# A change to a kernel

A Trainium2 kernel in raw Bass. Each change is traced through the code before it is run; then its result is given, and at the end why.

## The inputs

From the reference program:

~~~python
kernel_name = 'mk_adaln_ffn_d4_seqx_r8_717b09'
~~~

The reference program's inputs, by name, type and shape:

~~~text
x: float32 [64, 32, 512]
cond_128: float32 [64, 128]
fside_S_0: float32 [32]
L0_cond_weight: float32 [32, 8, 9]
L0_cond_c_weight: float32 [32, 128]
L0_ffn_lora_A: float32 [8, 16, 512]
L0_ffn_lora_B: float32 [8, 512, 16]
L0_ffn_W: float32 [512, 512]
L0_ffn_bias: float32 [512]
L0_ffn_lora_weights: float32 [8]
L1_cond_W0: float32 [128, 128]
L1_cond_b0: float32 [128]
L1_cond_W1: float32 [128, 128]
L1_cond_b1: float32 [128]
L1_cond_W2: float32 [128, 8]
L1_cond_b2: float32 [8]
L1_cond_weight: float32 [8, 32, 32, 1]
L1_cond_bias_k: float32 [8, 32]
L1_ffn_W_base: float32 [512, 512]
L1_ffn_b_base: float32 [512]
L1_ffn_W_router: float32 [8, 512]
L1_ffn_b_router: float32 [8]
L1_ffn_lora_A: float32 [8, 512, 16]
L1_ffn_lora_B: float32 [8, 16, 512]
L2_cond_W0: float32 [128, 128]
L2_cond_b0: float32 [128]
L2_cond_W1: float32 [128, 128]
L2_cond_b1: float32 [128]
L2_cond_W2: float32 [128, 8]
L2_cond_b2: float32 [8]
L2_cond_weight: float32 [8, 32, 32, 1]
L2_cond_bias_k: float32 [8, 32]
L2_ffn_gate_w: float32 [513, 3]
L2_ffn_gate_b: float32 [3]
L2_ffn_w1: float32 [3, 512, 512]
L2_ffn_b1: float32 [3, 512]
L2_ffn_w2: float32 [3, 512, 512]
L2_ffn_b2: float32 [3, 512]
L3_cond_W0: float32 [128, 128]
L3_cond_b0: float32 [128]
L3_cond_W1: float32 [128, 128]
L3_cond_b1: float32 [128]
L3_cond_W2: float32 [128, 8]
L3_cond_b2: float32 [8]
L3_cond_weight: float32 [8, 32, 32, 1]
L3_cond_bias_k: float32 [8, 32]
L3_ffn_weight: float32 [512, 512]
L3_ffn_weight_scale: float32 [1]
L3_ffn_bias: float32 [512]
~~~

## The kernel

This version passes the check below. Parts that the changes do not touch are left out, as marked.

~~~python
from contextlib import ExitStack
import concourse.bass as bass
from concourse import mybir
F32 = mybir.dt.float32
F32R = mybir.dt.float32r
ALU = mybir.AluOpType
ACT = mybir.ActivationFunctionType
AX = mybir.AxisListType
P = 128
B, S, D = 64, 32, 512
ROWS = B * S
TB = P // S
TILES = ROWS // P
GT = 2
GROUPS = TILES // GT
GR = GT * P
C = D // P
KM = 8
E1, R1 = 8, 16
E2 = 3
VIS = int(S * 0.3)
PH = 4
HALF = D // 2
WA, WB = HALF + E1 * R1, HALF + E1
GM = 72
GK = 64
L1W = C * (WA + WB) + D
L1PIECE = -(-L1W // (GROUPS - 2))
SPLIT = 96
AGG = S * S + S
CONST_IN = 4
WARM_UP = 7
PAIRS = (GROUPS - 2) // 2
FIRST = 2
# ... lines 35 to 37 left out
    def __init__(self, L, i, j):
        self.L, self.i, self.j = L, i, j
        self.g = 2 * i + j
        self.tiles = 2 * GROUPS * L + GT * self.g
        self.outs = {0: 2 * self.g, 1: 2 * GROUPS + 2 * self.g, 2: 4 * GROUPS + EV2 * self.g,
                     3: (4 + EV2) * GROUPS + 2 * self.g}[L]
    def later(self, by):
        i, j = self.i + (self.j + by) // 2, (self.j + by) % 2
        if isinstance(i, int) and i >= GROUPS // 2:
            return Group(self.L + 1, i - GROUPS // 2, j) if self.L < 3 else None
        return Group(self.L, i, j)
    def rows(self, tt):
        return GT * self.g + tt
    def x_count(self, tt):
        return self.outs + (EV2 - 2 if self.L == 2 else 0) + tt + 1 + FIRST
def build(nc, t):
    out_v = t["out"].rearrange("(g t p) d -> g p t d", t=GT, p=P)
    x_v = t["x"].rearrange("(g t p) d -> g p t d", t=GT, p=P)
    mix_d = nc.dram_tensor("mix_scratch", [3, B, S * S], F32, kind="Internal").ap()
    rowbias_d = nc.dram_tensor("rowbias_scratch", [4, ROWS], F32, kind="Internal").ap()
    with ExitStack() as ctx:
        def sb(name, shape, dt=F32, where=None):
            return (where or ctx).enter_context(nc.sbuf_tensor(name, shape, dt))
        def sem(name):
            return ctx.enter_context(nc.semaphore(name))
# ... lines 63 to 68 left out
        gw = sb("gate_split", [P, C, GM], F32R)
        b2s = sb("b2_split", [SPLIT, D], F32R)
# ... lines 71 to 91 left out
        gate_raw = small[:, tail_at + 2:].rearrange("p (c e) -> p c e", c=C)
# ... lines 93 to 105 left out
        ps = [ctx.enter_context(nc.psum_tensor(f"bank{k}", [P, D], F32)) for k in range(8)]
        OUT = (2, 4)
        SIDE = (3, 5)
        net0_in, nets_in, conv_in, lora_in, kern_in, ident_in = (sem("net0_in"), sem("nets_in"), sem("conv_in"), sem("lora_in"),
                                                                 sem("kern_in"), sem("ident_in"))
        const_in, phase_in = sem("const_in"), sem("phase_in")
        stage_in = [sem(f"stage_in{k}") for k in range(2)]
        rowbias_in = [sem(f"rowbias_in{k}") for k in range(2)]
        mix_in = [sem(f"mix_in{k}") for k in range(2)]
        x_in = [sem(f"x_in{k}") for k in range(2)]
        biasrow_in = sem("biasrow_in")
        ctx_out, agg_out = sem("ctx_out"), sem("agg_out")
        y_out = [sem(f"y_out{k}") for k in range(2)]
        net_mm, agg_mm, lora_mm, cond_mm = sem("net_mm"), sem("agg_mm"), sem("lora_mm"), sem("cond_mm")
# ... lines 120 to 122 left out
        bias_mm, bias_new = sem("bias_mm"), sem("bias_new")
        net_act, w_hi, small_hi, c_hi, xs_copy = (sem("net_act"), sem("w_hi"), sem("small_hi"), sem("c_hi"),
                                                  sem("xs_copy"))
        kern_hi, kern_lo = sem("kern_hi"), sem("kern_lo")
        agg_act, ht_hi, act_f, act_hi = sem("agg_act"), sem("ht_hi"), sem("act_f"), sem("act_hi")
        gate_exp, coeft_copy = sem("gate_exp"), sem("coeft_copy")
        net_dve, agg_dve, chain, w_sum, w_lo = sem("net_dve"), sem("agg_dve"), sem("chain"), sem("w_sum"), sem("w_lo")
        c_sum, hs_done, ht_lo, abs_done = sem("c_sum"), sem("hs_done"), sem("ht_lo"), sem("abs_done")
        logit_done, gate_sub, top_done, coef_done, x_new = (sem("logit_done"), sem("gate_sub"), sem("top_done"),
                                                            sem("coef_done"), sem("x_new"))
        ones_set, zeroed, c_lo, xb_done, act_lo = sem("ones_set"), sem("zeroed"), sem("c_lo"), sem("xb_done"), sem("act_lo")
        def halves(src, h, l):
            return [(src[:, 2 * k:2 * k + 2, :], 2, D, h[:, 2 * k:2 * k + 2, 0:D], l[:, 2 * k:2 * k + 2, 0:D])
                    for k in range(2)]
        flat = "p (c n) -> p c n"
        setup_pieces = halves(t["w0T"], w0h, w0l)
        N_L0 = len(setup_pieces)
        N_W1 = N_L0 + 2 * (GROUPS - 2)
        N_E1, N_E0, N_E2, N_L3 = N_W1 + 2, N_W1 + 4, N_W1 + 6, N_W1 + 8
        def staged(n, piece):
            return stage[n % 2][:, 0:piece[1] * piece[2]].rearrange(flat, c=piece[1])
        def load_piece(sp, n, par, piece):
            if not isinstance(n, int) or n >= 2:
                sp.wait_ge(w_lo, n - 1)
            sp.dma_start(staged(par, piece), piece[0]).then_inc(stage_in[par], 16)
        def split_hi(act, n, par, nth, piece, scaled=False):
            act.wait_ge(stage_in[par], 16 * nth)
            act.activation(piece[3], staged(par, piece), ACT.Copy,
                           scale=wscale if scaled else 1.0).then_inc(w_hi, 1)
        def split_lo(dve, n, par, piece, scaled=False):
            dve.wait_ge(w_hi, n + 1)
            if scaled:
                dve.scalar_tensor_tensor(out=piece[4], in0=staged(par, piece), scalar=wscale,
                                         in1=piece[3].bitcast(F32), op0=ALU.mult,
                                         op1=ALU.subtract).then_inc(w_lo, 1)
            else:
                dve.tensor_tensor(piece[4], staged(par, piece), piece[3].bitcast(F32),
                                  ALU.subtract).then_inc(w_lo, 1)
        def cond_view(bank):
            return ps[bank][:, :].rearrange(flat, c=C)
        THREE = ((0, 1), (0, 0), (1, 0))
        STEPS = [(a, w, c) for a, w in THREE for c in range(C)]
        def cond(pe, G, tt, first=False):
# ... lines 166 to 182 left out
        def x_tile(tt):
            return xs[:, TB * tt:TB * (tt + 1), :].rearrange("p b m -> p (b m)")[:, 0:D]
        def cond_ready(pe, G, tt, k):
            if k == 0:
                pe.wait_ge(c_hi, G.tiles + tt + 1)
            if STEPS[k][0] == 1 and STEPS[k][2] == 0:
                pe.wait_ge(c_lo, G.tiles + tt + 1)
        def out_free(pe, n):
            pe.wait_ge(x_new, n)
        def dense(pe, G, tt, wh, wl):
            out_free(pe, G.outs + tt + 1)
            for k, (a, w, c) in enumerate(STEPS):
                cond_ready(pe, G, tt, k)
                mm = pe.matmul(ps[OUT[tt]][:, :], (ch, cl)[a][G.j][:, c, tt * P:(tt + 1) * P],
                               (wh, wl)[w][:, c, 0:D], start=(k == 0), stop=(k == len(STEPS) - 1))
            mm.then_inc(out_mm, 1)
        def l1_main(pe, G, tt, steps=range(len(STEPS))):
            if steps[0] == 0:
                out_free(pe, G.outs + tt + 1)
            for k in steps:
                a, w, c = STEPS[k]
                cond_ready(pe, G, tt, k)
                for bank, lo, hi in ((OUT[tt], 0, WA), (SIDE[tt], WA, WA + WB)):
                    mm = pe.matmul(ps[bank][:, 0:hi - lo], (ch, cl)[a][G.j][:, c, tt * P:(tt + 1) * P],
                                   (l1h, l1l)[w][:, c, lo:hi], start=(k == 0), stop=(k == len(STEPS) - 1))
            if steps[-1] == len(STEPS) - 1:
                mm.then_inc(main_mm, 1)
        def l1_turn(pe, G, tt):
            pe.wait_ge(hs_done, GT * G.g + tt + 1)
            pe.transpose(ps[6 + tt][:, 0:P], hs[:, tt, :], ident[:, :]).then_inc(ht_mm, 1)
        def l1_adapt(pe, G, tt):
            pe.wait_ge(ht_lo, GT * G.g + tt + 1)
            for a, w in THREE:
                for bank, lo in ((OUT[tt], 0), (SIDE[tt], HALF)):
                    mm = pe.matmul(ps[bank][:, 0:HALF], (hth, htl)[a][:, tt, :], (lbh, lbl)[w][:, lo:lo + HALF],
                                   start=False, stop=True, skip_group_check=True)
            mm.then_inc(out_mm, 1)
        def gate_logits(pe, G):
            pe.wait_ge(c_lo, G.tiles + GT)
            for c in range(C):
                for w in (1, 0):
                    pe.matmul(ps[6][0:GM, 0:GR], gw[:, c, :], (ch, cl)[w][G.j][:, c, :],
                              start=(c == 0 and w == 1), stop=(c == C - 1 and w == 0))
            pe.wait_ge(abs_done, GT * (G.g + 1))
            pe.matmul(ps[6][:, GR:GR + 2 * GT * TB], ones[:, :], absum[:, :, :].rearrange("p k b -> p (k b)"),
                      start=True, stop=True).then_inc(gate_mm, 1)
        def gate_turn(pe, G):
            pe.wait_ge(logit_done, G.g + 1)
            for tt in range(GT):
                mm = pe.matmul(ps[7][:, 4 * tt:4 * tt + E2], gl[:, 1, tt * P:(tt + 1) * P], gate_sum,
                               start=True, stop=True)
            mm.then_inc(gatet_mm, 1)
        def gate_top(pe, G):
            pe.wait_ge(top_done, G.g + 1)
            pe.matmul(ps[6][:, 0:2 * GT * E2], token0[:, :], top[:, :, :, :].rearrange("p k t e -> p (k t e)"),
                      start=True, stop=True).then_inc(top_mm, 1)
        def coef_turn(pe, G):
            pe.wait_ge(coef_done, G.g + 1)
            for tt in range(GT):
                mm = pe.transpose(ps[7][0:SPLIT, tt * P:(tt + 1) * P], coef96[:, tt, :], ident[:, :])
            mm.then_inc(coeft_mm, 1)
        def expert_in(pe, G, e):
            for k in range(2):
                n = 2 * E2 * G.g + 2 * e + k + 1
                pe.wait_ge(act_f, n)
                for f in (2 * k, 2 * k + 1):
                    for c in range(C):
                        for a, w in THREE:
                            mm = pe.matmul(ps[SIDE[k]][:, (f % 2) * GR:(f % 2 + 1) * GR],
                                           (w1h, w1l)[a][:, e, c, f * P:(f + 1) * P], (ch, cl)[w][G.j][:, c, :],
                                           start=(c == 0 and (a, w) == THREE[0]),
                                           stop=(c == C - 1 and (a, w) == THREE[-1]))
                mm.then_inc(pre_mm, 1)
# ... lines 256 to 268 left out
        def expert_bias(pe, G):
            pe.wait_ge(coeft_copy, G.g + 1)
            for tt in range(GT):
                pe.matmul(ps[6 + tt][:, :], coefT[:, tt * P:(tt + 1) * P], b2s[:, :],
                          start=True, stop=True).then_inc(bias_mm, 1)
        def cond_hi(act, G, tt):
            act.wait_ge(c_sum, G.tiles + tt + 1)
            act.activation(ch[G.j][:, :, tt * P:(tt + 1) * P], cf[:, tt, :, :], ACT.Copy).then_inc(c_hi, 1)
        def copy_x(act, G, tt, before):
            act.wait_ge(cond_mm, before.tiles + tt + 1)
            act.wait_ge(x_new, Group(G.L - 1, G.i, G.j).x_count(tt))
            act.activation(x_tile(tt), x[:, G.rows(tt), :], ACT.Copy).then_inc(xs_copy, 1)
        def ahead_act(act, G, tiles=range(GT)):
            n1, n2 = G.later(1), G.later(2)
            for tt in tiles:
                if n1:
                    cond_hi(act, n1, tt)
                if n2 and n2.L:
                    copy_x(act, n2, tt, n1)
        def expert_act(act, G, e):
            buf = (3 * G.j + e) % 2
            for k in range(2):
# ... lines 291 to 299 left out
                act.wait_ge(act_f, n + FIRST)
                act.activation(ah[buf][:, 2 * k:2 * k + 2, :], af[:, k, :, :], ACT.Copy).then_inc(act_hi, 1)
        def linker(dve, base):
            n = [0]
            def link(ins):
                n[0] += 1
                ins.then_inc(chain, 1)
                dve.wait_ge(chain, base + n[0])
            return link, n
        def cond_sum(dve, G, tt, first=False):
            dve.wait_ge(rowbias_in[G.j], 16 * (GROUPS // 2 * G.L + G.i + 1))
            dve.wait_ge(cond_mm, G.tiles + tt + 1)
            if not first:
                dve.wait_ge(c_lo, G.tiles + tt + 1 - GT)
            dve.tensor_tensor(cf[:, tt, :, :], cond_view(tt),
                              rowbias[G.j][:, tt * P:(tt + 1) * P].unsqueeze(1).to_broadcast([P, C, P]),
                              ALU.add).then_inc(c_sum, 1)
            if G.L == 2:
                dve.wait_ge(c_sum, G.tiles + tt + 1)
                v = cf[:, tt, :, :].rearrange("p c (b r) -> p b c r", b=TB)
                for k, (lo, hi) in enumerate(((0, VIS), (VIS, S))):
                    r = dve.tensor_reduce(absum[:, k, tt * TB:(tt + 1) * TB], v[:, :, :, lo:hi], AX.XY, ALU.add,
                                          apply_absolute_value=True)
                r.then_inc(abs_done, 1)
        def ahead_dve(dve, G):
            n1 = G.later(1)
            if n1:
                for tt in range(GT):
                    cond_sum(dve, n1, tt)
        def add_out(dve, G, tt):
            dve.wait_ge(xb_done, GROUPS * min(G.L, 2) + G.g + 1)
            dve.wait_ge(out_mm, G.outs + tt + 1)
            row = x[:, G.rows(tt), :]
            if G.L == 1:
                dve.tensor_tensor(row[:, 0:HALF], ps[OUT[tt]][:, 0:HALF], row[:, 0:HALF], ALU.add)
                dve.tensor_tensor(row[:, HALF:D], ps[SIDE[tt]][:, 0:HALF], row[:, HALF:D], ALU.add)\
                   .then_inc(x_new, 1)
            else:
                dve.tensor_tensor(row, ps[OUT[tt]][:, :], row, ALU.add).then_inc(x_new, 1)
        def add_expert(dve, G, e, tt):
            n = G.outs + 2 * e + tt + 1
            dve.wait_ge(out_mm, n)
            if e == 1:
                dve.wait_ge(bias_new, GT * (G.g + 1))
            else:
                dve.wait_ge(x_new, n)
            row = x[:, G.rows(tt), :]
            dve.scalar_tensor_tensor(out=row, in0=ps[OUT[tt]][:, :], scalar=coef[:, tt, e:e + 1], in1=row,
                                     op0=ALU.mult, op1=ALU.add).then_inc(x_new, 1)
        def add_expert_bias(dve, G):
            for tt in range(GT):
                dve.wait_ge(bias_mm, GT * G.g + tt + 1)
                dve.wait_ge(x_new, G.outs + tt + 1 + FIRST)
                row = x[:, G.rows(tt), :]
                dve.tensor_tensor(row, ps[6 + tt][:, :], row, ALU.add).then_inc(bias_new, 1)
        def router(dve, G, tt, link):
# ... lines 356 to 368 left out
            link(dve.tensor_scalar(tau, total, -1.0, inv, ALU.add, ALU.mult))
            link(dve.tensor_scalar(w, z, tau, 0.0, ALU.subtract, ALU.max))
            dve.tensor_tensor(hs[:, tt, :].rearrange("p (e r) -> p e r", e=E1),
                              ps[OUT[tt]][:, HALF:WA].rearrange("p (e r) -> p e r", e=E1),
                              w.unsqueeze(2).to_broadcast([P, E1, R1]), ALU.mult).then_inc(hs_done, 1)
        def turned_lo(dve, G, tt):
            dve.wait_ge(ht_hi, GT * G.g + tt + 1)
            dve.tensor_tensor(htl[:, tt, :], ps[6 + tt][:, 0:P], hth[:, tt, :].bitcast(F32), ALU.subtract)\
               .then_inc(ht_lo, 1)
        def gate_ratio(dve, G, link):
# ... lines 379 to 390 left out
        def wide(v):
            return v.unsqueeze(2).to_broadcast([P, GT, E2])
        def gate_softmax(dve, G, link):
            dve.wait_ge(gatet_mm, G.g + 1)
            logits = ps[7][:, 0:4 * GT].rearrange("p (t e) -> p t e", t=GT)[:, :, 0:E2]
            link(dve.tensor_reduce(g1[:, 0, :], logits, AX.X, ALU.max))
            dve.tensor_tensor(g3[:, 0, :, :], logits, wide(g1[:, 0, :]), ALU.subtract).then_inc(gate_sub, 1)
            dve.wait_ge(gate_exp, G.g + 1)
            link(dve.tensor_reduce(g1[:, 1, :], g3[:, 1, :, :], AX.X, ALU.add))
# ... lines 400 to 409 left out
            dve.tensor_tensor(g3[:, 3, :, 0], g1[:, 6, :], g1[:, 7, :], ALU.add)
            dve.tensor_tensor(g1[:, 10, :], g1[:, 8, :], g1[:, 6, :], ALU.subtract)
            link(dve.tensor_tensor(g1[:, 11, :], g1[:, 7, :], g1[:, 8, :], ALU.add))
            dve.tensor_scalar(g3[:, 3, :, 1], g1[:, 10, :], 1.0, None, ALU.add)
# ... lines 414 to 422 left out
        def gate_coef(dve, G, link):
            dve.wait_ge(top_mm, G.g + 1)
            ranked = ps[6][:, 0:2 * GT * E2].rearrange("p (k t e) -> p k t e", k=2, t=GT)
            dve.tensor_tensor(g3[:, 4, :, :], ranked[:, 0, :, :], wide(g1[:, 0, :]), ALU.mult)
            link(dve.tensor_tensor(g3[:, 5, :, :], ranked[:, 1, :, :], wide(g1[:, 1, :]), ALU.mult))
            link(dve.tensor_tensor(coef[:, :, :], g3[:, 4, :, :], g3[:, 5, :, :], ALU.add))
            dve.tensor_copy(coef96[:, :, 0:E2].bitcast(F32R), coef[:, :, :])
            link(dve.tensor_copy(coef96[:, :, 32:32 + E2].bitcast(F32R), coef[:, :, :]))
            dve.tensor_tensor(coef96[:, :, 64:64 + E2], coef[:, :, :], coef96[:, :, 32:32 + E2], ALU.subtract)\
               .then_inc(coef_done, 1)
        def cond_lo(pool, G, tt):
            pool.wait_ge(c_hi, G.tiles + tt + 1)
            pool.tensor_tensor(cl[G.j][:, :, tt * P:(tt + 1) * P], cf[:, tt, :, :],
                               ch[G.j][:, :, tt * P:(tt + 1) * P].bitcast(F32), ALU.subtract).then_inc(c_lo, 1)
        def add_bias(pool, G):
            if G.L == 0:
                pool.wait_ge(x_in[G.j], 16 * (G.i + 1))
            else:
                pool.wait_ge(xs_copy, G.tiles - 2 * GROUPS + GT)
            rows = x[:, bass.ds(G.rows(0), GT), :]
            pool.tensor_tensor(rows, rows, biasrow[:, :].unsqueeze(1).to_broadcast([P, GT, D]), ALU.add)\
                .then_inc(xb_done, 1)
        def ahead_pool(pool, G):
            n1 = G.later(1)
            if n1:
                for tt in range(GT):
                    cond_lo(pool, n1, tt)
        def load_rowbias(sp, G):
            src = rowbias_d[G.L].rearrange("(g a r) -> g a r", a=1, r=GR)
            src = src[bass.ds(G.g, 1), :, :].rearrange("g a r -> (g a) r").to_broadcast([P, GR])
            sp.dma_start(rowbias[G.j][:, :], src).then_inc(rowbias_in[G.j], 16)
        def load_mix(sp, G):
            src = mix_d[G.L - 1].rearrange("(g t b) (i o) -> g b i t o", t=GT, b=TB, i=S)
            for b in range(TB):
                sp.dma_start(mix[G.j][b * S:(b + 1) * S, :, b * S:(b + 1) * S],
                             src[bass.ds(G.g, 1), b].rearrange("g i t o -> (g i) t o")).then_inc(mix_in[G.j], 16)
        def load_x(sp, G):
            sp.dma_start(x[:, bass.ds(G.rows(0), GT), :],
                         x_v[bass.ds(G.g, 1)].rearrange("g p t d -> (g p) t d")).then_inc(x_in[G.j], 16)
        def load_phases(sp, G):
            src = t["phases"].rearrange("p (g b) m -> g p b m", g=GROUPS)
            sp.dma_start(xs[:, :, 1:1 + P], src[bass.ds(G.g, 1)].rearrange("g p b m -> (g p) b m"))\
              .then_inc(phase_in, 16)
        def store_y(sp, G):
            for tt in range(GT):
                sp.wait_ge(x_new, G.x_count(tt))
                sp.dma_start(out_v[bass.ds(G.g, 1)][:, :, tt, :].rearrange("g p d -> (g p) d"),
                             x[:, G.rows(tt), :]).then_inc(y_out[tt], 16)
        def prefetch(sp, G):
            n1, n2 = G.later(1), G.later(2)
            sp.wait_ge(cond_mm, G.tiles + GT)
            if n2 and n2.L:
                load_mix(sp, n2)
            if n2:
                sp.wait_ge(c_sum, G.tiles + GT)
                load_rowbias(sp, n2)
            if n2 and n2.L == 0:
                sp.wait_ge(x_in[G.j], 16 * (G.i + 1))
                load_x(sp, n2)
                sp.wait_ge(cond_mm, n1.tiles + GT)
                load_phases(sp, n2)
        def layer(eng, L, step):
            if L == 2:
                for j in range(2):
                    step(Group(L, 0, j))
            with eng.Fori(1 if L == 2 else 0, PAIRS) as i:
                for j in range(2):
                    step(Group(L, i, j))
            for j in range(2):
                step(Group(L, PAIRS, j))
        def first_of(G):
            return isinstance(G.i, int) and G.g == 0
        G0 = Group(0, 0, 0)
        with ExitStack() as tmp:
            NETS = (("condT", B), ("cwT", S), ("netb", 2 * 3), ("netw", 2 * 3 * P), ("netw2", 3 * KM))
            NET0 = B + S + 2 * 3 + 3 * P
            netpack = sb("net_pack", [P, sum(w for _, w in NETS)], where=tmp)
            at = [0]
            def part(width):
                at[0] += width
                return netpack[:, at[0] - width:at[0]]
# ... lines 504 to 506 left out
            netw2 = netw2.rearrange("p (l n) -> p l n", l=3)
            rows64 = sb("rows64", [B, S + 3 * KM], where=tmp)
            fside, netb2 = rows64[:, 0:S], rows64[:, S:]
            kern = sb("mix_kernels", [SPLIT, 3 * AGG], where=tmp)
            kern_split = sb("mix_kernels_split", [SPLIT, 3, AGG], F32R, where=tmp)
            hid = sb("net_hidden", [P, 2, 3, B], where=tmp)
            att = sb("att", [B, 4, 3, KM], where=tmp)
            attm = sb("att_stat", [B, 3, 3], where=tmp)
            att_split = sb("att_split", [B, 3, SPLIT], where=tmp)
            attT = sb("att_t", [SPLIT, 3, B], F32R, where=tmp)
            agg = x[0:B, TILES - 7:TILES, :].rearrange("b t d -> b (t d)")[:, 0:3 * AGG]
            agg = agg.rearrange("b (l n) -> b l n", l=3)
            ctx0 = sb("ctx0", [B, S], where=tmp)
            lora = sb("lora0", [P, 2 * D + 1], where=tmp)
            lbs = sb("lora_b0_scaled", [P, D], where=tmp)
            b2raw = sb("b2_raw", [SPLIT, D], where=tmp)
            AGG_BANKS, BIAS_BANK = ((4, 5), (2, 6), (7, 3)), 2
            def store_mixed(sp, L):
                sp.wait_ge(agg_act, L + 1)
                sp.wait_ge(agg_dve, L + 2)
                sp.dma_start(mix_d[L], agg[:, L, 0:S * S]).then_inc(agg_out, 16)
                sp.dma_start(rowbias_d[L + 1].rearrange("(b o) -> b o", o=S), agg[:, L, S * S:AGG])\
                  .then_inc(agg_out, 16)
            def setup_sync(sp):
                sp.dma_start(netpack[:, 0:NET0], t["netpack"][:, 0:NET0]).then_inc(net0_in, 16)
                sp.dma_start(conv_w[:, :, :], t["conv_w"]).then_inc(conv_in, 16)
                sp.wait_ge(zeroed, 1)
                load_phases(sp, G0)
                sp.dma_start(rows64[:, :], t["rows64"].to_broadcast([B, S + 3 * KM])).then_inc(nets_in, 16)
                sp.dma_start(netpack[:, NET0:], t["netpack"][:, NET0:]).then_inc(nets_in, 16)
                sp.dma_start(lora[:, :], t["lora0"]).then_inc(lora_in, 16)
                sp.dma_start(ident[:, :], t["ident"]).then_inc(ident_in, 16)
                for n in range(2):
                    load_piece(sp, n, n, setup_pieces[n])
                sp.wait_ge(net_dve, 1)
                sp.dma_start(rowbias_d[0].rearrange("(b o) -> b o", o=S), ctx0[:, :]).then_inc(ctx_out, 16)
                sp.wait_ge(zeroed, 3)
                for k in range(3):
                    sp.dma_start(kern[32 * k:32 * k + KM, :], t["kern"]).then_inc(kern_in, 16)
                sp.dma_start(small[:, :], t["small"]).then_inc(const_in, 16)
                sp.dma_start(b2raw[:, :], t["b2"]).then_inc(const_in, 16)
                sp.dma_start(wide_row[:, :], t["wide_row"].to_broadcast([P, E1 + 1])).then_inc(const_in, 16)
                sp.dma_start(token0[:, :], t["token0"]).then_inc(const_in, 16)
                sp.wait_ge(ctx_out, 16)
                for j in range(2):
                    load_rowbias(sp, Group(0, 0, j))
                sp.wait_ge(cond_mm, GT)
                load_phases(sp, Group(0, 0, 1))
                sp.dma_start(biasrow[:, :], t["bias0"].to_broadcast([P, D])).then_inc(biasrow_in, 16)
                for j in range(2):
                    load_x(sp, Group(0, 0, j))
                for L in range(3):
                    store_mixed(sp, L)
            def setup_gpsimd(pool):
                pool.memset(ones[:, :], 1.0).then_inc(ones_set, 1)
                pool.memset(xs[:, :, :], 0.0).then_inc(zeroed, 1)
                pool.memset(att_split[:, :, :], 0.0).then_inc(zeroed, 1)
                pool.memset(kern[:, :], 0.0).then_inc(zeroed, 1)
                pool.memset(gw[:, :, :].bitcast(F32), 0.0).then_inc(zeroed, 1)
                for k in range(FIRST):
                    pool.memset(mix[k][:, :, :], 0.0).then_inc(act_lo, 1)
                pool.memset(coef96[:, :, :], 0.0).then_inc(zeroed, 1)
                for tt in range(GT):
                    cond_lo(pool, G0, tt)
            def setup_tensor(pe):
                pe.wait_ge(ones_set, 1)
                for _ in range(WARM_UP):
                    pe.matmul(ps[7][:, 0:P], ones[:, :], ones[:, :], start=True, stop=True)
                pe.wait_ge(net0_in, 16)
                pe.matmul(ps[3][0:B, 0:S], condT, cwT, start=True, stop=True).then_inc(net_mm, 1)
                for L in range(3):
                    mm = pe.matmul(ps[2][:, B * L:B * L + B], netw[:, 0, L, :], condT, start=True, stop=True)
                mm.then_inc(net_mm, 1)
                pe.wait_ge(conv_in, 16)
                cond(pe, G0, 0, first=True)
                pe.wait_ge(nets_in, 16 * 2)
                pe.wait_ge(net_act, 1)
                pe.wait_ge(net_dve, 1)
                for L in range(3):
                    mm = pe.matmul(ps[3][:, B * L:B * L + B], netw[:, 1, L, :], hid[:, 0, L, :],
                                   start=True, stop=True)
                mm.then_inc(net_mm, 1)
                cond(pe, G0, 1, first=True)
                pe.wait_ge(net_act, 2)
                for L in range(3):
                    mm = pe.matmul(ps[2][0:B, KM * L:KM * (L + 1)], hid[:, 1, L, :], netw2[:, L, :],
                                   start=True, stop=True)
                mm.then_inc(net_mm, 1)
                pe.wait_ge(net_dve, 2)
                for c in range(C):
                    pe.matmul(ps[4 + c][:, :], lora[:, c * P:(c + 1) * P], lbs[:, :], start=True, stop=True)\
                      .then_inc(lora_mm, 1)
                pe.wait_ge(ident_in, 16)
                pe.wait_ge(net_dve, 4)
                for L in range(3):
                    mm = pe.transpose(ps[3][0:SPLIT, B * L:B * (L + 1)], att_split[:, L, :], ident[0:B, 0:B])
                mm.then_inc(net_mm, 1)
                pe.wait_ge(net_dve, 5)
                pe.wait_ge(kern_lo, 1)
                pe.wait_ge(w_sum, 2)
                for L in range(3):
                    mm = pe.matmul(ps[BIAS_BANK][0:B, L * S:(L + 1) * S], attT[:, L, :], kern_split[:, L, 2 * D:AGG],
                                   start=True, stop=True)
                mm.then_inc(agg_mm, 1)
                for L in range(3):
                    if L == 1:
                        pe.wait_ge(agg_dve, 1)
                    for k in range(2):
                        mm = pe.matmul(ps[AGG_BANKS[L][k]][0:B, :], attT[:, L, :], kern_split[:, L, k * D:(k + 1) * D],
                                       start=True, stop=True)
                    mm.then_inc(agg_mm, 1)
            def setup_scalar(act):
                act.wait_ge(net0_in, 16)
                for k, bank in enumerate((2, 3)):
                    act.wait_ge(net_mm, k + 2)
                    for L in range(3):
                        a = act.activation(hid[:, k, L, :], ps[bank][:, B * L:B * L + B], ACT.Gelu,
                                           bias=netb[:, k, L:L + 1])
                    a.then_inc(net_act, 1)
                    if k == 0:
                        act.wait_ge(kern_in, 16 * 3)
                        act.activation(kern_split[:, :, :], kern[:, :].rearrange("p (l n) -> p l n", l=3), ACT.Copy)\
                           .then_inc(kern_hi, 1)
                act.wait_ge(net_dve, 3)
                act.activation(att[:, 2, :, :], att[:, 1, :, :], ACT.Exp).then_inc(net_act, 1)
                for n in range(2):
                    act.wait_ge(w_sum, n + 1)
                    split_hi(act, n, n, 1, setup_pieces[n])
                act.wait_ge(const_in, 16 * CONST_IN)
                act.wait_ge(zeroed, 5)
                act.activation(b2s[:, :], b2raw[:, :], ACT.Copy).then_inc(small_hi, 1)
                act.activation(gw[:, :, 0:E2], gate_raw, ACT.Copy).then_inc(small_hi, 1)
                cond_hi(act, G0, 0)
                for L in range(3):
                    act.wait_ge(agg_mm, L + 2)
                    act.activation(agg[:, L, 0:D], ps[AGG_BANKS[L][0]][0:B, :], ACT.Copy)\
                       .then_inc(agg_act, 1)
                    if L == 0:
                        cond_hi(act, G0, 1)
            def setup_vector(dve):
                link, n = linker(dve, 0)
                dve.wait_ge(nets_in, 16 * 2)
                dve.wait_ge(net_mm, 1)
                dve.tensor_tensor(ctx0[:, :], ps[3][0:B, 0:S], fside, ALU.add).then_inc(net_dve, 1)
                dve.wait_ge(lora_in, 16)
                dve.tensor_scalar(lbs[:, :], lora[:, D:2 * D], lora[:, 2 * D:2 * D + 1], 2.0, ALU.mult, ALU.mult)\
                   .then_inc(net_dve, 1)
                dve.wait_ge(kern_hi, 1)
                dve.tensor_tensor(kern_split[32:64, :, :], kern[32:64, :].rearrange("p (l n) -> p l n", l=3),
                                  kern_split[32:64, :, :].bitcast(F32), ALU.subtract).then_inc(kern_lo, 1)
                by_net = "p (l k) -> p l k"
                dve.wait_ge(net_mm, 4)
                link(dve.tensor_tensor(att[:, 0, :, :], ps[2][0:B, 0:3 * KM].rearrange(by_net, l=3),
                                       netb2.rearrange(by_net, l=3), ALU.add))
                link(dve.tensor_reduce(attm[:, 0, :], att[:, 0, :, :], AX.X, ALU.max))
                dve.tensor_tensor(att[:, 1, :, :], att[:, 0, :, :],
                                  attm[:, 0, :].unsqueeze(2).to_broadcast([B, 3, KM]), ALU.subtract)\
                   .then_inc(net_dve, 1)
                def add_adapters(k):
                    dve.wait_ge(stage_in[k], 16)
                    for c in range(2):
                        dve.wait_ge(lora_mm, 2 * k + c + 1)
                        rows = stage[k][:, c * D:(c + 1) * D]
                        a = dve.tensor_tensor(rows, ps[4 + 2 * k + c][:, :], rows, ALU.add)
                    a.then_inc(w_sum, 1)
                add_adapters(0)
                dve.wait_ge(net_act, 3)
                link(dve.tensor_reduce(attm[:, 1, :], att[:, 2, :, :], AX.X, ALU.add))
                link(dve.reciprocal(attm[:, 2, :], attm[:, 1, :]))
                link(dve.tensor_tensor(att[:, 3, :, :], att[:, 2, :, :],
                                       attm[:, 2, :].unsqueeze(2).to_broadcast([B, 3, KM]), ALU.mult))
                dve.wait_ge(zeroed, 2)
                dve.tensor_copy(att_split[:, :, 0:KM].bitcast(F32R), att[:, 3, :, :])
                link(dve.tensor_copy(att_split[:, :, 32:32 + KM].bitcast(F32R), att[:, 3, :, :]))
                dve.tensor_tensor(att_split[:, :, 64:64 + KM], att[:, 3, :, :], att_split[:, :, 32:32 + KM],
                                  ALU.subtract).then_inc(net_dve, 1)
                add_adapters(1)
                dve.wait_ge(net_mm, 5)
                dve.tensor_copy(attT[:, :, :], ps[3][0:SPLIT, 0:3 * B].rearrange("p (l b) -> p l b", l=3))\
                   .then_inc(net_dve, 1)
                split_lo(dve, 0, 0, setup_pieces[0])
                cond_sum(dve, G0, 0, first=True)
                dve.wait_ge(agg_mm, 1)
                dve.tensor_copy(agg[:, :, 2 * D:AGG], ps[BIAS_BANK][0:B, 0:3 * S].rearrange(by_net, l=3))\
                   .then_inc(agg_dve, 1)
                split_lo(dve, 1, 1, setup_pieces[1])
                cond_sum(dve, G0, 1, first=True)
                for L in range(3):
                    dve.wait_ge(agg_mm, L + 2)
                    dve.tensor_copy(agg[:, L, D:2 * D], ps[AGG_BANKS[L][1]][0:B, :]).then_inc(agg_dve, 1)
                    if L == 1:
                        dve.wait_ge(agg_act, 2)
                        dve.wait_ge(small_hi, 2)
                        dve.tensor_tensor(b2s[32:64, :], b2raw[32:64, :], b2s[32:64, :].bitcast(F32),
                                          ALU.subtract).then_inc(x_new, 1)
                        dve.tensor_tensor(gw[:, :, 32:32 + E2], gate_raw, gw[:, :, 0:E2].bitcast(F32),
                                          ALU.subtract).then_inc(x_new, 1)
                assert n[0] == CHAIN0
        w1h, w1l = sb("w1_hi", [P, E2, C, D], F32R), sb("w1_lo", [P, E2, C, D], F32R)
        def l1_piece(G):
            g, by_group = bass.ds(G.g, 1), "p (g n) -> p g n"
            hi, lo = (r[:, :].rearrange(by_group, n=L1PIECE)[:, g, :] for r in l1row)
            return N_L0 + 2 * G.g, 0, 2 + G.g, (t["l1row"][:, g, :], 1, L1PIECE, hi, lo)
        def w1_piece(G):
            e, c = bass.ds(G.i, 1), slice(2 * G.j, 2 * G.j + 2)
            hi, lo = (w[:, e, c, :].rearrange("p e c f -> p (e c) f") for w in (w1h, w1l))
            return N_L0 + 2 * G.g + 1, 1, 2 + G.g, (
                t["w1"][e, :, c, :].rearrange("e p c f -> (e p) c f"), 2, D, hi, lo)
        static_pieces = (halves(t["w2"][1], w5h, w5l) + halves(t["w2"][0], w0h, w0l) +
                         halves(t["w2"][2], l1h, l1l) + halves(t["w3T"], w1h[:, 0], w1l[:, 0]))
        def pieces_of(G):
            if G.L == 0 and not isinstance(G.i, int):
                return [l1_piece(G), w1_piece(G)]
            if G.L in (0, 1) and isinstance(G.i, int):
                return [fixed_piece(2 * G.L + G.j)]
            return []
        def fixed_piece(k):
            n = N_W1 + k
            return n, n % 2, n // 2 + 1, static_pieces[k]
        with nc.Block() as block:
            @block.sync
            def _(sp):
                def step(G):
                    for n, par, _, piece in pieces_of(G):
                        load_piece(sp, n, par, piece)
                    prefetch(sp, G)
                setup_sync(sp)
                sp.wait_ge(agg_out, 16 * 6)
                for L in range(3):
                    if L == 2:
                        for k in (4, 5):
                            n, par, _, piece = fixed_piece(k)
                            load_piece(sp, n, par, piece)
                    layer(sp, L, step)
                    if L == 0 or L == 2:
                        k = 1 + L // 2
                        sp.wait_ge(xb_done, GROUPS * k)
                        sp.dma_start(biasrow[:, :], t[f"bias{1 if k == 1 else 3}"].to_broadcast([P, D]))\
                          .then_inc(biasrow_in, 16)
                    if L == 2:
                        for k in (6, 7):
                            n, par, _, piece = fixed_piece(k)
                            load_piece(sp, n, par, piece)
                def last(G):
                    prefetch(sp, G)
                    store_y(sp, G)
# ... lines 753 to 756 left out
            def _(pe):
                def step0(G):
                    for tt in range(GT):
                        cond(pe, G.later(1), tt)
                    pe.wait_ge(w_lo, N_L0)
                    for tt in range(GT):
                        dense(pe, G, tt, w0h, w0l)
                EARLY, MIDDLE, LATE = range(8), range(8, 11), range(11, len(STEPS))
# ... lines 765 to 799 left out
                def step3(G):
                    n1 = G.later(1)
                    if n1:
                        for tt in range(GT):
                            cond(pe, n1, tt)
                    for tt in range(GT):
                        dense(pe, G, tt, w1h[:, 0], w1l[:, 0])
# ... lines 807 to 811 left out
                layer(pe, 1, step1)
                pe.wait_ge(x_new, Group(2, 0, 0).outs + FIRST)
                layer(pe, 2, step2)
                pe.wait_ge(w_lo, N_L3)
                layer(pe, 3, step3)
            @block.scalar
            def _(act):
                def step0(G):
                    pieces = pieces_of(G)
                    for tt in range(GT):
                        ahead_act(act, G, [tt])
                        for p in pieces[tt:tt + 1]:
                            split_hi(act, *p)
                def step1(G):
                    n1, n2 = G.later(1), G.later(2)
                    for tt in range(GT):
                        copy_x(act, n2, tt, n1)
                        act.wait_ge(ht_mm, GT * G.g + tt + 1)
                        act.activation(hth[:, tt, :], ps[6 + tt][:, 0:P], ACT.Copy).then_inc(ht_hi, 1)
                        cond_hi(act, n1, tt)
                    for p in pieces_of(G):
                        split_hi(act, *p)
                def step2(G):
# ... lines 835 to 843 left out
                    act.wait_ge(coeft_mm, G.g + 1)
                    act.activation(coefT[:, :], ps[7][0:SPLIT, 0:GR], ACT.Copy).then_inc(coeft_copy, 1)
                    expert_act(act, G, 2)
                setup_scalar(act)
                for k in range(FIRST):
                    act.activation(hth[:, k, :], ident[:, :], ACT.Copy).then_inc(act_f, 1)
                layer(act, 0, step0)
                act.wait_ge(out_mm, 2 * GROUPS)
# ... lines 852 to 858 left out
            def _(dve):
                def step0(G):
                    pieces = pieces_of(G)
                    for tt in range(GT):
                        cond_sum(dve, G.later(1), tt)
                        for n, par, _, piece in pieces[tt:tt + 1]:
                            split_lo(dve, n, par, piece)
                    for tt in range(GT):
                        add_out(dve, G, tt)
                def step1(G):
                    link, n = linker(dve, CHAIN0 + CHAIN1 * G.g)
                    for tt in range(GT):
                        router(dve, G, tt, link)
                        cond_sum(dve, G.later(1), tt)
                        turned_lo(dve, G, tt)
                        add_out(dve, G, tt)
                    for k, par, _, piece in pieces_of(G):
                        split_lo(dve, k, par, piece)
                    assert n[0] == CHAIN1, n
                def step2(G):
# ... lines 879 to 884 left out
                    for tt in range(GT):
                        add_expert(dve, G, 0, tt)
                        if first_of(G):
                            k, par, _, piece = fixed_piece(4 + tt)
                            split_lo(dve, k, par, piece)
                    add_expert_bias(dve, G)
                    last = isinstance(G.i, int) and G.g == GROUPS - 1
                    for tt in range(GT):
                        add_expert(dve, G, 1, tt)
                        if last:
                            k, par, _, piece = fixed_piece(6 + tt)
                            split_lo(dve, k, par, piece, scaled=True)
                    for tt in range(GT):
                        add_expert(dve, G, 2, tt)
                def step3(G):
                    ahead_dve(dve, G)
                    for tt in range(GT):
                        add_out(dve, G, tt)
# ... lines 903 to 907 left out
            @block.gpsimd
            def _(pool):
                def step(G):
                    add_bias(pool, G)
                    ahead_pool(pool, G)
                def step2(G):
                    ahead_pool(pool, G)
                    for e in range(E2):
                        buf = (3 * G.j + e) % 2
                        for k in range(2):
                            pool.wait_ge(act_hi, 2 * E2 * G.g + 2 * e + k + 1)
                            pool.tensor_tensor(al[buf][:, 2 * k:2 * k + 2, :], af[:, k, :, :],
                                               ah[buf][:, 2 * k:2 * k + 2, :].bitcast(F32), ALU.subtract)\
                                .then_inc(act_lo, 1)
                setup_gpsimd(pool)
                for L, count in ((0, 1), (1, 2), (2, 0), (3, 3)):
                    if L != 2:
                        pool.wait_ge(biasrow_in, 16 * count)
                    layer(pool, L, step2 if L == 2 else step)
def lay_out(i):
    import numpy as np
# ... lines 929 to 953 left out
    q["netpack"] = np.concatenate(
        [a["cond_128"].T, a["L0_cond_c_weight"].T] + [n[k].reshape(P, 1) for k in ("b0", "b1") for n in nets] +
        [n[k] for k in ("W0", "W1") for n in nets] + [n["W2"] for n in nets], 1)
    q["rows64"] = np.concatenate([a["fside_S_0"]] + [n["b2"] for n in nets]).reshape(1, S + 3 * KM)
    q["kern"] = np.stack([np.concatenate([n["weight"][..., 0].transpose(0, 2, 1).reshape(KM, S * S),
                                          n["bias_k"]], 1) for n in nets], 1).reshape(KM, 3 * AGG)
    def chunks(m):
        return m.reshape(C, P, -1).transpose(1, 0, 2)
# ... lines 962 to 970 left out
    small = [np.tile(np.arange(1, E1 + 1, dtype=f), (P, 1)),
# ... lines 972 to 984 left out
def kernel(**inputs):
# ... lines 986 to 991 left out
    t = {k[3:]: nc.dram_tensor(k, list(v.shape), mybir.dt.from_np(v.dtype), kind="ExternalInput").ap()
         for k, v in arrays.items()}
    t["out"] = nc.dram_tensor("out", [ROWS, D], F32, kind="ExternalOutput").ap()
# ... lines 995 to 998 left out
~~~

## The check

Each version is built for the chip and then run in the instruction-level simulator with its race detector on. The run must end, and the outputs must be finite and agree with the reference within bounds. A version can fail by a data race, a semaphore race, a deadlock, NaN or inf, wrong values, a read of memory that it has not written, or a refusal by the build. The simulator fills memory that was never written with NaN and refuses most reads of bytes that still belong to an earlier tile.

## Change 1, to the kernel above

~~~diff
--- before.py
+++ after.py
@@ -477,10 +477,11 @@
                 sp.wait_ge(c_sum, G.tiles + GT)
                 load_rowbias(sp, n2)
             if n2 and n2.L == 0:
-                sp.wait_ge(x_in[G.j], 16 * (G.i + 1))
-                load_x(sp, n2)
                 sp.wait_ge(cond_mm, n1.tiles + GT)
                 load_phases(sp, n2)
+                sp.wait_ge(x_in[G.j], 16 * (G.i + 1))
+                sp.wait_ge(agg_out, 16 * 6)
+                load_x(sp, n2)
         def layer(eng, L, step):
             if L == 2:
                 for j in range(2):
@@ -521,12 +522,16 @@
             lbs = sb("lora_b0_scaled", [P, D], where=tmp)
             b2raw = sb("b2_raw", [SPLIT, D], where=tmp)
             AGG_BANKS, BIAS_BANK = ((4, 5), (2, 6), (7, 3)), 2
-            def store_mixed(sp, L):
-                sp.wait_ge(agg_act, L + 1)
-                sp.wait_ge(agg_dve, L + 2)
-                sp.dma_start(mix_d[L], agg[:, L, 0:S * S]).then_inc(agg_out, 16)
-                sp.dma_start(rowbias_d[L + 1].rearrange("(b o) -> b o", o=S), agg[:, L, S * S:AGG])\
+            def store_mixed(eng, L):
+                eng.wait_ge(agg_act, L + 1)
+                eng.wait_ge(agg_dve, L + 2)
+                eng.dma_start(mix_d[L], agg[:, L, 0:S * S]).then_inc(agg_out, 16)
+                eng.dma_start(rowbias_d[L + 1].rearrange("(b o) -> b o", o=S), agg[:, L, S * S:AGG])\
                   .then_inc(agg_out, 16)
+            def split_kern(eng, L):
+                eng.wait_ge(kern_hi, L + 1)
+                eng.tensor_tensor(kern_split[32:64, L, :], kern[32:64, L * AGG:(L + 1) * AGG],
+                                  kern_split[32:64, L, :].bitcast(F32), ALU.subtract).then_inc(kern_lo, 1)
             def setup_sync(sp):
                 sp.dma_start(netpack[:, 0:NET0], t["netpack"][:, 0:NET0]).then_inc(net0_in, 16)
                 sp.dma_start(conv_w[:, :, :], t["conv_w"]).then_inc(conv_in, 16)
@@ -535,14 +540,14 @@
                 sp.dma_start(rows64[:, :], t["rows64"].to_broadcast([B, S + 3 * KM])).then_inc(nets_in, 16)
                 sp.dma_start(netpack[:, NET0:], t["netpack"][:, NET0:]).then_inc(nets_in, 16)
                 sp.dma_start(lora[:, :], t["lora0"]).then_inc(lora_in, 16)
+                sp.wait_ge(zeroed, 2)
+                for k in range(3):
+                    sp.dma_start(kern[32 * k:32 * k + KM, :], t["kern"]).then_inc(kern_in, 16)
                 sp.dma_start(ident[:, :], t["ident"]).then_inc(ident_in, 16)
                 for n in range(2):
                     load_piece(sp, n, n, setup_pieces[n])
                 sp.wait_ge(net_dve, 1)
                 sp.dma_start(rowbias_d[0].rearrange("(b o) -> b o", o=S), ctx0[:, :]).then_inc(ctx_out, 16)
-                sp.wait_ge(zeroed, 3)
-                for k in range(3):
-                    sp.dma_start(kern[32 * k:32 * k + KM, :], t["kern"]).then_inc(kern_in, 16)
                 sp.dma_start(small[:, :], t["small"]).then_inc(const_in, 16)
                 sp.dma_start(b2raw[:, :], t["b2"]).then_inc(const_in, 16)
                 sp.dma_start(wide_row[:, :], t["wide_row"].to_broadcast([P, E1 + 1])).then_inc(const_in, 16)
@@ -555,19 +560,28 @@
                 sp.dma_start(biasrow[:, :], t["bias0"].to_broadcast([P, D])).then_inc(biasrow_in, 16)
                 for j in range(2):
                     load_x(sp, Group(0, 0, j))
-                for L in range(3):
-                    store_mixed(sp, L)
             def setup_gpsimd(pool):
                 pool.memset(ones[:, :], 1.0).then_inc(ones_set, 1)
                 pool.memset(xs[:, :, :], 0.0).then_inc(zeroed, 1)
+                pool.memset(kern[:, :], 0.0).then_inc(zeroed, 1)
                 pool.memset(att_split[:, :, :], 0.0).then_inc(zeroed, 1)
-                pool.memset(kern[:, :], 0.0).then_inc(zeroed, 1)
                 pool.memset(gw[:, :, :].bitcast(F32), 0.0).then_inc(zeroed, 1)
                 for k in range(FIRST):
                     pool.memset(mix[k][:, :, :], 0.0).then_inc(act_lo, 1)
                 pool.memset(coef96[:, :, :], 0.0).then_inc(zeroed, 1)
-                for tt in range(GT):
-                    cond_lo(pool, G0, tt)
+                pool.wait_ge(zeroed, 5)
+                split_kern(pool, 2)
+                pool.wait_ge(kern_lo, 3)
+                cond_lo(pool, G0, 0)
+                pool.wait_ge(agg_act, 2)
+                pool.wait_ge(small_hi, 2)
+                pool.wait_ge(c_lo, 1)
+                pool.tensor_tensor(b2s[32:64, :], b2raw[32:64, :], b2s[32:64, :].bitcast(F32),
+                                   ALU.subtract).then_inc(x_new, 1)
+                pool.wait_ge(x_new, 1)
+                pool.tensor_tensor(gw[:, :, 32:32 + E2], gate_raw, gw[:, :, 0:E2].bitcast(F32),
+                                   ALU.subtract).then_inc(x_new, 1)
+                cond_lo(pool, G0, 1)
             def setup_tensor(pe):
                 pe.wait_ge(ones_set, 1)
                 for _ in range(WARM_UP):
@@ -602,7 +616,7 @@
                     mm = pe.transpose(ps[3][0:SPLIT, B * L:B * (L + 1)], att_split[:, L, :], ident[0:B, 0:B])
                 mm.then_inc(net_mm, 1)
                 pe.wait_ge(net_dve, 5)
-                pe.wait_ge(kern_lo, 1)
+                pe.wait_ge(kern_lo, 3)
                 pe.wait_ge(w_sum, 2)
                 for L in range(3):
                     mm = pe.matmul(ps[BIAS_BANK][0:B, L * S:(L + 1) * S], attT[:, L, :], kern_split[:, L, 2 * D:AGG],
@@ -625,8 +639,9 @@
                     a.then_inc(net_act, 1)
                     if k == 0:
                         act.wait_ge(kern_in, 16 * 3)
-                        act.activation(kern_split[:, :, :], kern[:, :].rearrange("p (l n) -> p l n", l=3), ACT.Copy)\
-                           .then_inc(kern_hi, 1)
+                        for L in range(3):
+                            act.activation(kern_split[:, L, :], kern[:, L * AGG:(L + 1) * AGG], ACT.Copy)\
+                               .then_inc(kern_hi, 1)
                 act.wait_ge(net_dve, 3)
                 act.activation(att[:, 2, :, :], att[:, 1, :, :], ACT.Exp).then_inc(net_act, 1)
                 for n in range(2):
@@ -643,6 +658,8 @@
                        .then_inc(agg_act, 1)
                     if L == 0:
                         cond_hi(act, G0, 1)
+                for L in range(3):
+                    store_mixed(act, L)
             def setup_vector(dve):
                 link, n = linker(dve, 0)
                 dve.wait_ge(nets_in, 16 * 2)
@@ -651,9 +668,8 @@
                 dve.wait_ge(lora_in, 16)
                 dve.tensor_scalar(lbs[:, :], lora[:, D:2 * D], lora[:, 2 * D:2 * D + 1], 2.0, ALU.mult, ALU.mult)\
                    .then_inc(net_dve, 1)
-                dve.wait_ge(kern_hi, 1)
-                dve.tensor_tensor(kern_split[32:64, :, :], kern[32:64, :].rearrange("p (l n) -> p l n", l=3),
-                                  kern_split[32:64, :, :].bitcast(F32), ALU.subtract).then_inc(kern_lo, 1)
+                for L in range(2):
+                    split_kern(dve, L)
                 by_net = "p (l k) -> p l k"
                 dve.wait_ge(net_mm, 4)
                 link(dve.tensor_tensor(att[:, 0, :, :], ps[2][0:B, 0:3 * KM].rearrange(by_net, l=3),
@@ -675,7 +691,7 @@
                 link(dve.reciprocal(attm[:, 2, :], attm[:, 1, :]))
                 link(dve.tensor_tensor(att[:, 3, :, :], att[:, 2, :, :],
                                        attm[:, 2, :].unsqueeze(2).to_broadcast([B, 3, KM]), ALU.mult))
-                dve.wait_ge(zeroed, 2)
+                dve.wait_ge(zeroed, 3)
                 dve.tensor_copy(att_split[:, :, 0:KM].bitcast(F32R), att[:, 3, :, :])
                 link(dve.tensor_copy(att_split[:, :, 32:32 + KM].bitcast(F32R), att[:, 3, :, :]))
                 dve.tensor_tensor(att_split[:, :, 64:64 + KM], att[:, 3, :, :], att_split[:, :, 32:32 + KM],
@@ -684,23 +700,16 @@
                 dve.wait_ge(net_mm, 5)
                 dve.tensor_copy(attT[:, :, :], ps[3][0:SPLIT, 0:3 * B].rearrange("p (l b) -> p l b", l=3))\
                    .then_inc(net_dve, 1)
-                split_lo(dve, 0, 0, setup_pieces[0])
                 cond_sum(dve, G0, 0, first=True)
                 dve.wait_ge(agg_mm, 1)
                 dve.tensor_copy(agg[:, :, 2 * D:AGG], ps[BIAS_BANK][0:B, 0:3 * S].rearrange(by_net, l=3))\
                    .then_inc(agg_dve, 1)
-                split_lo(dve, 1, 1, setup_pieces[1])
                 cond_sum(dve, G0, 1, first=True)
+                for k in range(2):
+                    split_lo(dve, k, k, setup_pieces[k])
                 for L in range(3):
                     dve.wait_ge(agg_mm, L + 2)
                     dve.tensor_copy(agg[:, L, D:2 * D], ps[AGG_BANKS[L][1]][0:B, :]).then_inc(agg_dve, 1)
-                    if L == 1:
-                        dve.wait_ge(agg_act, 2)
-                        dve.wait_ge(small_hi, 2)
-                        dve.tensor_tensor(b2s[32:64, :], b2raw[32:64, :], b2s[32:64, :].bitcast(F32),
-                                          ALU.subtract).then_inc(x_new, 1)
-                        dve.tensor_tensor(gw[:, :, 32:32 + E2], gate_raw, gw[:, :, 0:E2].bitcast(F32),
-                                          ALU.subtract).then_inc(x_new, 1)
                 assert n[0] == CHAIN0
         w1h, w1l = sb("w1_hi", [P, E2, C, D], F32R), sb("w1_lo", [P, E2, C, D], F32R)
         def l1_piece(G):
@@ -731,7 +740,6 @@
                         load_piece(sp, n, par, piece)
                     prefetch(sp, G)
                 setup_sync(sp)
-                sp.wait_ge(agg_out, 16 * 6)
                 for L in range(3):
                     if L == 2:
                         for k in (4, 5):
~~~

### Trace

1. Hunks in order.
- prefetch: `load_phases` now precedes `load_x`, and `sp.wait_ge(agg_out, 16 * 6)` is added before `load_x`.
- `store_mixed` takes an engine. `split_kern` is new, one slice of `kern_split` per L, on kern_hi and kern_lo.
- setup_sync: the kern DMAs move up and wait zeroed 2. The `store_mixed` calls go.
- setup_gpsimd: memset order changes. `split_kern(pool, 2)`, the b2s and gw residuals (two x_new increments) and new waits arrive.
- setup_tensor: kern_lo 3 instead of 1.
- setup_scalar: three kern copies, three kern_hi, and `store_mixed(act, L)` at the end.
- setup_vector: `split_kern` for L 0 and 1, zeroed 3, the `split_lo` calls move later, and the b2s and gw work goes along with waits agg_act 2 and small_hi 2.
- sync body: the `agg_out` wait before the layers goes.

2. agg aliases x. TILES = 16, so `x[0:B, TILES - 7:TILES, :]` is tiles 9 to 15, and 3*AGG = 3168 of 3584 columns are used. Does a `load_x` overwrite agg before it is stored? Setup loads groups 0 and 1, which are tiles 0 to 3. Every other load comes from prefetch, after agg_out reaches 96. Six DMAs of 16 make exactly 96, so a partial count cannot satisfy the wait. The Trainium skill's DMA page says only the full count means the data landed, and this wait uses the full count. Group 2's load at i=0, j=0 already waits. Tile 9 belongs to group 4, loaded later still.

3. What else did the removed sync wait protect? `load_mix` reads `mix_d`, and `load_rowbias` for L of 1 or more reads `rowbias_d[1..3]`. The first such n2 comes from Group(0, 3, 0), after six loop steps on sync that each passed the 96 wait. Earlier `load_rowbias` calls read `rowbias_d[0]`, covered by `sp.wait_ge(ctx_out, 16)`, in rows the ACT stores do not write. This is ordered by sync's own program order.

4. The stores on ACT: `eng.wait_ge(agg_act, L + 1)` covers its own copies. `agg_dve, L + 2` covers DVE: value 1 is the bias columns, values 2 to 4 are the D:2D copies. A DMA from ACT is legal HWDGE. Afterwards ACT goes on to layer 0.

5. zeroed counts: xs 1, kern 2, att_split 3, gw 4, coef96 5. The kern DMA waits 2, which is the kern memset. DVE waits 3 before `att_split`. `load_phases` waits 1. ACT's `zeroed, 5` precedes its gw write. All match the new order.

6. `split_kern`: ACT writes slice L on all 96 partitions with in and out shape [96, 1056], then kern_hi L+1. DVE waits 1 and 2, Pool waits 3, and each rewrites partitions 32:64 of its own slice. kern_lo gets two DVE increments and one Pool increment, and both waiters ask for 3, the total, so no mixture is ambiguous. The operands are SBUF only, which Pool may touch. Pool writes of split residuals already exist in `cond_lo`.

7. Pool deadlock check. `split_kern(pool, 2)` needs kern_hi 3, which needs kern_in 48 (zeroed 2) and net_mm 2: early. kern_lo 3 needs DVE after lora_in. `cond_lo(G0, 0)` needs c_hi 1, from ACT after small_hi. agg_act 2 needs ACT past `cond_hi(G0, 1)`, which needs c_sum 2. DVE's `cond_sum(G0, 1, first=True)` skips the c_lo wait, so it does not depend on Pool's `cond_lo`. agg_mm 3 needs agg_dve 1, which DVE issues before that cond_sum. PE's kern_lo 3 precedes agg_mm and comes from Pool before the agg_act wait. No cycle appears.

8. DVE's moved `split_lo` calls wait w_hi 1 and 2. ACT's `split_hi` needs w_sum 1 and 2, both issued by `add_adapters` before. ACT then needs c_sum 1 and 2, now issued before the `split_lo` calls. Sync's piece n=2 waits w_lo 1 and n=3 waits w_lo 2, and PE waits `w_lo, N_L0` = 2. All are reached.

9. x_new now has two producers. The first two increments release OUT banks 2 and 4 to `dense`, through `out_free` with 1 and 2. ACT reads bank 4 at agg_act 1 and bank 2 at agg_act 2, and Pool waits agg_act 2 before either increment. DVE's read of bank 2 as BIAS_BANK is agg_dve 1, awaited by PE before it rewrites that bank. No bank conflict arises here.

10. Can a DVE increment stand in for Pool's second one in the wait for 2? DVE's first `add_out` follows `cond_sum` of group 1, whose `c_lo, G.tiles + tt + 1 - GT` reaches 2 at tt=1. c_lo 2 comes from `cond_lo(G0, 1)`, issued on Pool after the gw op. `add_out` also waits xb_done 1, from a still later Pool op. The Trainium skill's GPSIMD page says each core takes instruction N+1 only after its share of N, and completion needs all eight cores, so gw's completion precedes that of `cond_lo`. Its warning about another core's partitions does not bite, because these ops work on the same partitions and only count completions. Two waiters see an unambiguous order.

11. Temporary memory: w1h and w1l are allocated after tmp closes and may overlay `b2raw`, `kern` and `kern_split`. Can ACT's first w1 write race Pool's read of b2raw? ACT's step0 runs `cond_hi(n1, 1)` before splitting the w1 piece. That needs c_sum 4, which needs c_lo 2. `cond_lo(G0, 1)` follows `pool.wait_ge(x_new, 1)`, so the b2s op has completed. The first piece, at tt=0, goes to `l1row`, not to w1. Pool's kern read is closed by kern_lo 3, and PE's `kern_split` reads by agg_mm 4, awaited by ACT. DVE's w1l writes wait on w_hi. The overlay is safe.

12. b2s and gw: ACT writes them, with small_hi 2 before Pool reads. Pool's memset of gw is covered by zeroed 5. Their consumers come in layer 2, after `pe.wait_ge(x_new, Group(2, 0, 0).outs + FIRST)`, a count that includes Pool's two. `gate_raw` lives in `small`, outside tmp.

13. Reordered prefetch: waiting `cond_mm, n1.tiles + GT` before `load_x` needs PE's cond of group g+1, whose phases were loaded one step before. PE may first need `add_out` of group g-2, whose x came from prefetch of g-4 or setup. No circular wait. Waits inside cond are left out and unchanged.

14. DVE's dropped agg_act 2 and small_hi 2: its later reads of banks 2 and 4 come after out_mm, hence after x_new from Pool, which carries both waits.

15. Forecast: no fault survives. The riskiest access is Pool's read of `b2raw` in memory w1 may reuse, closed by `pool.wait_ge(x_new, 1)` before the last `cond_lo` together with DVE's c_lo wait. The shared x_new count is next, closed by c_lo 2 and xb_done 1. A pass is expected.

Verdict before the run: it passes the check (chance of passing: 82 in 100).

### Result

The version passed the check.

## Why change 1 passed

A near version failed with a data race:

~~~text
RaceCondition: Serialization hazard (Pool instruction with Q7 core 2 writing SBUF partitions 32-47 then Pool instruction with Q7 core 0 writing SBUF partitions 32-47): the earlier instruction is Pool instruction #12 and engine Pool is only synchronized with Pool instructions through #7 when the current instruction issues; two Q7 cores both reading, or both writing, the same 16 SBUF partitions at the same time can corrupt data and hang the Pool engine (seen on trn2 hardware). Make the Pool engine wait for the earlier instruction's completion before it issues the current one.
Earlier instruction:
[cut]
~~~

From that version to this one:

~~~diff
--- before.py
+++ after.py
@@ -570,10 +570,14 @@
                     pool.memset(mix[k][:, :, :], 0.0).then_inc(act_lo, 1)
                 pool.memset(coef96[:, :, :], 0.0).then_inc(zeroed, 1)
+                pool.wait_ge(zeroed, 5)
                 split_kern(pool, 2)
+                pool.wait_ge(kern_lo, 3)
                 cond_lo(pool, G0, 0)
                 pool.wait_ge(agg_act, 2)
                 pool.wait_ge(small_hi, 2)
+                pool.wait_ge(c_lo, 1)
                 pool.tensor_tensor(b2s[32:64, :], b2raw[32:64, :], b2s[32:64, :].bitcast(F32),
                                    ALU.subtract).then_inc(x_new, 1)
+                pool.wait_ge(x_new, 1)
                 pool.tensor_tensor(gw[:, :, 32:32 + E2], gate_raw, gw[:, :, 0:E2].bitcast(F32),
                                    ALU.subtract).then_inc(x_new, 1)
~~~

The riskiest new thing is that Pool now runs instructions whose operands start at partition 32: `split_kern(pool, 2)` on `kern_split[32:64, L, :]` and the `b2s[32:64, :]` residual. The message counts Q7 cores from an operand's start partition. So partitions 32-47 belong to core 2 in an instruction starting at 0, and to core 0 in one starting at 32. The message states the hazard: two cores writing the same 16 partitions, with no wait on the earlier instruction's completion.

The message's pair is likely the `coef96` memset, then `split_kern(pool, 2)`. Without `pool.wait_ge(zeroed, 5)`, Pool learns only through `kern_hi` and the kern DMAs' `zeroed, 2` that the kern memset finished. That is the third memset and `coef96` is the eighth, five apart, as #7 and #12 are.

The other added lines close the later changes of start: `pool.wait_ge(kern_lo, 3)` before `cond_lo(pool, G0, 0)`, `pool.wait_ge(c_lo, 1)` before `b2s`, and `pool.wait_ge(x_new, 1)` before `gw`. The near run stopped at one pair, so each of these omitted alone was not run. In the earlier passing kernel both 32:64 residuals ran on the Vector engine, and the printed Pool setup operands started at partition 0.

The trace in hindsight. The pass was forecast for reasons that miss the real risk. Steps 5 and 7 count `zeroed` and find no cycle, but no step asks what `zeroed, 5` orders between two Pool instructions. Step 10 meets the cross-core warning only for the `gw` residual and `cond_lo(G0, 1)`, which both start at partition 0, so it holds there; it is never carried to the 32:64 operands. Step 11 credits `pool.wait_ge(x_new, 1)` with protecting reused memory, not with separating cores. Step 13 leans on `cond`, partly left out. The simulator pass settles the doubts over deadlock, the shared `x_new` count and memory reuse for that run only, not for the chip.

To carry over. When work moves to Pool on operands that start at another partition than its neighbours', check that Pool waits for the earlier instruction's completion at each change of start partition, even where the two touch different tensors.
